# A change to a kernel

A Trainium2 kernel in Tile for eight cores. Each change is traced through the code before it is run; then its result is given, and at the end why.

## The inputs

From the reference program:

~~~python
kernel_name = 'mk_adaln_ffn_d1_seqx_r4_4a0a41'
~~~

The reference program's inputs, by name, type and shape, before any split over the cores:

~~~text
x: bfloat16 [2, 1024, 256]
cond_1024: bfloat16 [2, 256]
L0_cond_Wx: bfloat16 [256, 256]
L0_cond_Wh: bfloat16 [256, 256]
L0_cond_b: bfloat16 [256]
L0_ffn_gate_w: bfloat16 [8, 256]
L0_ffn_wg: bfloat16 [8, 1024, 256]
L0_ffn_wu: bfloat16 [8, 1024, 256]
L0_ffn_wd: bfloat16 [8, 256, 1024]
~~~

## The kernel

This version passes the check below.

~~~python
import concourse.bass as bass
from concourse import mybir
from concourse.libnrt import (
    PhysicalAddress,
    get_dma_mask_from_physical,
    logical_to_physical_core_id,
)
from concourse.masks import make_identity
BF = mybir.dt.bfloat16
FH = mybir.dt.float16
F32 = mybir.dt.float32
ACT = mybir.ActivationFunctionType
OP = mybir.AluOpType
AX = mybir.AxisListType
L = 4
NG = 6
WARM = L * (NG - 1)
HALO = 32
TT = 128
XC = HALO + TT
CAP = 96
BIG = 256
NARM = 128
def input_shard_spec():
    return {}
def _peer(arm, rank):
    base = arm.logical - arm.logical % 8
    phys = logical_to_physical_core_id(base + rank, arm.node_id_4, trn_type="TRN2")
    legal = get_dma_mask_from_physical(int(arm) % 128, phys)
    return PhysicalAddress.from_phys(phys, node_id=arm.node_id_4), legal
def _pick(legal, first, n):
    out, k = 0, 0
    engines = [e for e in range(16) if legal >> e & 1]
    for i in range(n):
        out |= 1 << engines[(first + i) % len(engines)]
    return out
def _die_exchange(tc, cc, sem, done, dst, src):
    for arm in tc.SwitchCoreId([mybir.EngineType.Pool], n=NARM):
        me = arm.logical % 8
        die = me & 4
        tr = []
        for j in range(4):
            pa, legal = _peer(arm, die + j)
            mask = 0xF << (4 * j)
            assert mask & legal == mask
            tr.append(
                bass.RemoteDMATransfer(
                    dma_engine_mask=mask,
                    srcs=[bass.Src(src(j))],
                    dsts=[bass.Dst(dst(me & 3), rid=pa.rid, pnc=pa.pnc, write_sem=sem.sem)],
                )
            )
        cc.remote_dma_fused(tr, local_sem=done)
ROWS = {
    0: [(0, 0, 96, 0)],
    1: [(0, 96, 32, 0), (1, 0, 64, 32)],
    2: [(1, 64, 64, 0), (2, 0, 32, 64)],
    3: [(2, 32, 96, 0)],
}
def _return_rows(tc, cc, sem, done, dst, src, to):
    share = 16 // len(to)
    for arm in tc.SwitchCoreId([mybir.EngineType.Pool], n=NARM):
        me = arm.logical % 8
        die = me & 4
        tr = []
        for n, j in enumerate(to):
            pa, legal = _peer(arm, die + j)
            first = n * share
            for m, (t, p0, rows, q0) in enumerate(ROWS[j]):
                cnt = share if len(ROWS[j]) == 1 else share * (1 if rows == 32 else 3) // 4
                mask = ((1 << cnt) - 1) << first
                first += cnt
                assert mask & legal == mask
                tr.append(
                    bass.RemoteDMATransfer(
                        dma_engine_mask=mask,
                        srcs=[bass.Src(src(t, p0, rows))],
                        dsts=[bass.Dst(dst(me & 3, q0, rows), rid=pa.rid, pnc=pa.pnc, write_sem=sem.sem)],
                    )
                )
        cc.remote_dma_fused(tr, local_sem=done)
def kernel(tc, ins, outs):
    nc = tc.nc
    E = mybir.EngineType
    with (
        tc.sbuf_pool(name="sb", bufs=1) as sb,
        tc.sbuf_pool(name="wk", bufs=3) as wk,
        tc.psum_pool(name="pa", bufs=4) as pa,
        tc.psum_pool(name="pb", bufs=4) as pb,
        tc.manual_schedule(engines={E.PE, E.Activation, E.DVE, E.SP}),
    ):
        _body(tc, nc, ins, outs[0], sb, wk, pa, pb)
def _body(tc, nc, ins, out, sb, wk, pa, pb):
    x, cond = ins["x"], ins["cond_1024"]
    Wx_d, Wh_d, b_d = ins["L0_cond_Wx"], ins["L0_cond_Wh"], ins["L0_cond_b"]
    gw_d, wg_d, wu_d, wd_d = (
        ins["L0_ffn_gate_w"],
        ins["L0_ffn_wg"],
        ins["L0_ffn_wu"],
        ins["L0_ffn_wd"],
    )
    recv = [sb.tile([128, 4, 2, CAP], FH, name=f"recv{e}") for e in range(2)]
    yrecv = [sb.tile([CAP, 4, 256], BF, name=f"yrecv{e}") for e in range(2)]
    obuf = [[sb.tile([128, 2, 256], BF, name=f"obuf{q}{b}") for b in range(2)] for q in range(4)]
    Wx = sb.tile([128, 2, 256], BF, name="Wx")
    nc.sync.dma_start(out=Wx[:], in_=Wx_d.rearrange("(k p) h -> p k h", p=128))
    Wh = sb.tile([128, 2, 256], BF, name="Wh")
    nc.sync.dma_start(out=Wh[:], in_=Wh_d.rearrange("(k p) h -> p k h", p=128))
    pid_a = nc.scalar.partition_id()
    xh = sb.tile([HALO, 2, 256], BF, name="xh")
    hoff = nc.scalar.snap(((pid_a + 7) & 7) * TT + (TT - HALO))
    nc.scalar.dma_start(
        out=xh[:], in_=x[:, bass.ds(hoff, HALO), :].rearrange("b p d -> p b d")
    )
    xm = sb.tile([128, 2, 256], BF, name="xm")
    nc.scalar.dma_start(
        out=xm[:], in_=x[:, bass.ds(pid_a * TT, TT), :].rearrange("b p d -> p b d")
    )
    dumb = sb.tile([128, 512], BF, name="dumb")
    nc.vector.memset(dumb[:], 0.0)
    warm = sb.tile([128, 1], F32, name="warm")
    nc.vector.memset(warm[:], 0.0)
    nc.scalar.activation(warm[:], warm[:], ACT.Silu)
    def warm_pe(n):
        dps = pa.tile([128, 512], F32, name="dps", tag="A")
        for i in range(n):
            nc.tensor.matmul(dps[:], lhsT=dumb[:, 0:128], rhs=dumb[:], start=True, stop=True)
    warm_pe(7)
    identb = sb.tile([128, 128], BF, name="identb")
    make_identity(nc, identb[:])
    brow = sb.tile([1, 256], BF, name="brow")
    nc.gpsimd.dma_start(out=brow[:], in_=b_d[None, :])
    small = sb.tile([2, 256], BF, name="small")
    nc.gpsimd.dma_start(out=small[:], in_=cond[:, :])
    gw = sb.tile([8, 256], BF, name="gw")
    nc.gpsimd.dma_start(out=gw[:], in_=gw_d[:, :])
    pid_s = nc.sync.partition_id()
    j_s = nc.sync.snap((pid_s & 3) * 2)
    wn = {}
    for e in range(2):
        for kind, d in ((0, wg_d), (1, wu_d)):
            t = sb.tile([128, 8, 256], BF, name=f"wn{kind}{e}")
            nc.sync.dma_start(
                out=t[:],
                in_=d[bass.ds(j_s + e, 1), :, :].rearrange("o (i p) h -> p (o i) h", p=128),
            )
            wn[kind, e] = t
        t = sb.tile([128, 2, 1024], BF, name=f"wn2{e}")
        nc.sync.dma_start(
            out=t[:],
            in_=wd_d[bass.ds(j_s + e, 1), :, :].rearrange("o (t p) i -> p (o t) i", p=128),
        )
        wn[2, e] = t
    cm = sb.tile([128, 2, 8], F32, name="cm")
    nc.vector.memset(cm[:], 0.0)
    nc.vector.memset(cm[:, 0, 1:8], 1.0)
    nc.vector.memset(cm[:, 1, 0:1], 1.0)
    ind = sb.tile([128, 2, XC], BF, name="ind")
    nc.vector.memset(ind[:], 0.0)
    nc.vector.memset(ind[0:1, :, :], 1.0)
    h0x = sb.tile([128, 2, 3], BF, name="h0x")
    nc.vector.memset(h0x[:], 0.0)
    aug = sb.tile([128, 256], BF, name="aug")
    nc.vector.memset(aug[:], 0.0)
    pid_v = nc.vector.partition_id()
    masks = sb.tile([128, 2], F32, name="masks")
    nc.vector.tensor_copy(masks[:], cm[:, :, bass.ds(pid_v, 1)].rearrange("p a b -> p (a b)"))
    nc.vector.tensor_scalar(
        ind[0:1, :, 0:HALO], ind[0:1, :, 0:HALO], masks[0:1, 0:1], None, op0=OP.mult
    )
    nc.vector.scalar_tensor_tensor(
        ind[0:3, :, HALO], identb[0:3, 1:3], masks[0:3, 1:2], ind[0:3, :, HALO],
        op0=OP.mult, op1=OP.add,
    )
    tri = sb.tile([128, 128], BF, name="tri")
    nc.gpsimd.memset(tri[:], 1.0)
    nc.gpsimd.affine_select(
        out=tri[:], in_=tri[:], pattern=[[1, 128]], compare_op=OP.is_gt, fill=0.0,
        base=0, channel_multiplier=-1,
    )
    nc.gpsimd.affine_select(
        out=tri[:], in_=tri[:], pattern=[[1, 128]], compare_op=OP.not_equal, fill=-float(BIG),
        base=0, channel_multiplier=-1,
    )
    ones = sb.tile([128, 128], BF, name="ones")
    nc.gpsimd.memset(ones[:], 1.0)
    iota_i = sb.tile([128, 4, CAP], mybir.dt.int32, name="iota_i")
    nc.gpsimd.iota(iota_i[:], pattern=[[0, 4], [1, CAP]], base=-BIG, channel_multiplier=0)
    iota1 = sb.tile([128, 4, CAP], BF, name="iota1")
    nc.gpsimd.tensor_copy(iota1[:], iota_i[:])
    for q in range(4):
        for b in range(2):
            nc.gpsimd.memset(obuf[q][b][:], 0.0)
    tp0 = pb.tile([128, 2, 2], BF, name="tp0", tag="B")
    for k in range(2):
        nc.tensor.transpose(tp0[:, k, :], small[0:2, k * 128 : (k + 1) * 128], identb[0:2, 0:2])
    nc.vector.tensor_copy(h0x[:, :, 1:3], tp0[:])
    xT = sb.tile([128, 2, 2, XC], BF, name="xT")
    tp = pb.tile([128, 2, 2, TT], BF, name="tpx", tag="B")
    for k in range(2):
        for b in range(2):
            nc.tensor.transpose(tp[:, k, b, :], xm[:, b, k * 128 : (k + 1) * 128], identb[:])
    nc.vector.tensor_copy(xT[:, :, :, HALO:XC], tp[:])
    tph = pb.tile([128, 2, 2, HALO], BF, name="tph", tag="B")
    for k in range(2):
        for b in range(2):
            nc.tensor.transpose(
                tph[:, k, b, :], xh[:, b, k * 128 : (k + 1) * 128], identb[0:HALO, 0:HALO]
            )
    nc.scalar.activation(xT[:, :, :, 0:HALO], tph[:], ACT.Copy, scale=masks[:, 0:1])
    aps = pb.tile([3, 256], F32, name="aps", tag="B")
    for k in range(2):
        nc.tensor.matmul(aps[:], lhsT=h0x[:, k, :], rhs=Wh[:, k, :], start=(k == 0), stop=False)
    nc.tensor.matmul(aps[:], lhsT=identb[0:1, 0:3], rhs=brow[:], start=False, stop=True)
    nc.scalar.copy(aug[0:3, :], aps[:])
    def prefill(g):
        ps = pa.tile([128, 2, 2 * TT], F32, name="ps", tag="A")
        w0 = HALO - WARM + L * g
        jobs = []
        for src_ in (0, 1, 2):
            for m in range(2):
                ms = slice(m * 128, (m + 1) * 128)
                o = ps[:, m, :].rearrange("p (b t) -> p b t", b=2)
                if src_ < 2:
                    lhsT, rhs = Wx[:, src_, ms], xT[:, src_, :, w0 : w0 + TT]
                else:
                    lhsT, rhs = aug[:, ms], ind[:, :, w0 : w0 + TT]
                def job(o=o, lhsT=lhsT, rhs=rhs, first=(src_ == 0 and m == 0)):
                    nc.tensor.matmul(o, lhsT=lhsT, rhs=rhs, start=first, stop=False, skip_group_check=True)
                jobs.append(job)
        return ps, jobs
    ps, jobs = prefill(0)
    for jb in jobs[:4]:
        jb()
    for jb in jobs[4:]:
        jb()
    gwT = sb.tile([128, 2, 8], BF, name="gwT")
    tpg = pb.tile([128, 2, 8], BF, name="tpg", tag="B")
    for k in range(2):
        nc.tensor.transpose(tpg[:, k, :], gw[:, k * 128 : (k + 1) * 128], identb[0:8, 0:8])
    nc.vector.tensor_copy(gwT[:], tpg[:])
    identh = sb.tile([128, 128], FH, name="identh")
    nc.vector.tensor_copy(identh[:], identb[:])
    wT = [sb.tile([128, 2, 2, 1024], BF, name=f"wT{kind}") for kind in range(3)]
    wdT = wT[2][:].rearrange("p e q (i h) -> p e (q i) h", h=256)
    def wprep():
        for e in range(2):
            for kind in range(3):
                for q in range(2):
                    tpw = pb.tile([128, 1024], BF, name="tpw", tag="B")
                    for n in range(8):
                        if kind < 2:
                            src_ = wn[kind, e][:, n, q * 128 : (q + 1) * 128]
                        else:
                            it = q * 4 + n // 2
                            src_ = wn[2, e][:, n % 2, it * 128 : (it + 1) * 128]
                        nc.tensor.transpose(tpw[:, n * 128 : (n + 1) * 128], src_, identb[:])
                        if n == 7:
                            nc.vector.tensor_copy(wT[kind][:, e, q, :], tpw[:])
                        yield
    wp = wprep()
    hT = sb.tile([128, 2, 2 * TT], FH, name="hT")
    hw = sb.tile([128, 2, 64], FH, name="hw")
    hs = None
    nxt = None
    for g in range(NG):
        for s in range(L):
            pv = ps[:].rearrange("p m (c s) -> p m c s", s=L)[:, :, :, s]
            if hs is not None:
                for m in range(2):
                    for k in range(2):
                        nc.tensor.matmul(
                            pv[:, m, :], lhsT=Wh[:, k, m * 128 : (m + 1) * 128],
                            rhs=hs[:, k, :], start=False, stop=(k == 1),
                            skip_group_check=True,
                        )
            if g == NG - 2 and s == L - 1:
                hs = hw[:]
            elif g < NG - 1:
                ht = wk.tile([128, 2, 64], FH, name="ht")
                hs = ht[:]
            else:
                hs = hT[:].rearrange("p m (c s) -> p m c s", s=L)[:, :, :, s]
            nc.scalar.activation(hs, pv, ACT.Tanh)
            if g + 1 < NG:
                if s == 0:
                    nxt, jobs = prefill(g + 1)
                for jb in jobs[2 * s : 2 * s + 2]:
                    jb()
            if g + s > 0:
                for _ in range(7 if s == L - 1 or g == NG - 1 else 3):
                    next(wp, None)
        ps = nxt
    for _ in wp:
        pass
    lg = pb.tile([128, 2, 8], F32, name="lg", tag="B")
    for b in range(2):
        for k in range(2):
            nc.tensor.matmul(
                lg[:, b, :], lhsT=hT[:, k, b * TT : (b + 1) * TT], rhs=gwT[:, k, :],
                start=(b == 0 and k == 0), stop=(k == 1), skip_group_check=True,
            )
    th = pb.tile([128, 2, 256], FH, name="th", tag="B")
    for b in range(2):
        for k in range(2):
            nc.tensor.transpose(
                th[:, b, k * 128 : (k + 1) * 128], hT[:, k, b * TT : (b + 1) * TT], identh[:]
            )
    m8 = sb.tile([128, 2, 8], F32, name="m8")
    for b in range(2):
        nc.vector.max(m8[:, b, :], lg[:, b, :])
    sel = sb.tile([128, 2, 8], BF, name="sel")
    nc.vector.tensor_tensor(
        sel[:], lg[:], m8[:, :, 1:2].to_broadcast([128, 2, 8]), op=OP.is_ge
    )
    cnt = pb.tile([128, 2, 8], F32, name="cnt", tag="B")
    nc.tensor.matmul(cnt[:, 0, :], lhsT=tri[:], rhs=sel[:, 0, :], start=True, stop=True, skip_group_check=True)
    nc.tensor.matmul(cnt[:, 1, :], lhsT=tri[:], rhs=sel[:, 1, :], start=False, stop=False, skip_group_check=True)
    nc.tensor.matmul(cnt[:, 1, :], lhsT=ones[:], rhs=sel[:, 0, :], start=False, stop=True, skip_group_check=True)
    warm_pe(1)
    htok = sb.tile([128, 2, 256], FH, name="htok")
    nc.scalar.copy(htok[:], th[:])
    warm_pe(2)
    P = [sb.tile([128, 2, 4, CAP], BF, name=f"P{par}") for par in range(2)]
    disp = [sb.tile([128, 4, 2, CAP], FH, name=f"disp{par}") for par in range(2)]
    def one_hot(par, b):
        nc.vector.tensor_tensor(
            P[par][:, b],
            iota1[:],
            cnt[:, b, :].rearrange("p (j e) -> p j e", e=2)[:, :, par : par + 1].to_broadcast([128, 4, CAP]),
            op=OP.is_equal,
        )
    def dispatch(par):
        dps_ = [pa.tile([128, 4, CAP], F32, name="dp", tag="A") for k in range(2)]
        for b in range(2):
            for k in range(2):
                nc.tensor.matmul(
                    dps_[k][:].rearrange("p e s -> p (e s)"),
                    lhsT=htok[:, b, k * 128 : (k + 1) * 128],
                    rhs=P[par][:, b].rearrange("p e s -> p (e s)"),
                    start=(b == 0), stop=(b == 1),
                )
        nc.scalar.copy(disp[par][:, :, 0, :], dps_[0][:])
        return lambda: nc.vector.tensor_copy(disp[par][:, :, 1, :], dps_[1][:])
    one_hot(0, 0)
    one_hot(0, 1)
    evac = dispatch(0)
    one_hot(1, 0)
    evac()
    one_hot(1, 1)
    dispatch(1)()
    is1 = sb.tile([128, 2, 8], F32, name="is1")
    nc.vector.tensor_tensor(
        is1[:], lg[:], m8[:, :, 0:1].to_broadcast([128, 2, 8]), op=OP.is_ge
    )
    dl = sb.tile([128, 2], F32, name="dl")
    nc.vector.tensor_sub(dl[:], m8[:, :, 0], m8[:, :, 1])
    th1 = sb.tile([128, 2], F32, name="th1")
    nc.scalar.activation(th1[:], dl[:], ACT.Tanh, scale=0.5)
    w2 = sb.tile([128, 2], F32, name="w2")
    nc.vector.tensor_scalar(w2[:], th1[:], -0.5, 0.5, op0=OP.mult, op1=OP.add)
    wt = sb.tile([128, 2, 8], F32, name="wt")
    wtb = sb.tile([128, 2, 8], BF, name="wtb")
    for b in range(2):
        nc.vector.tensor_scalar(wt[:, b, :], is1[:, b, :], th1[:, b : b + 1], None, op0=OP.mult)
        nc.vector.scalar_tensor_tensor(
            wtb[:, b, :], sel[:, b, :], w2[:, b : b + 1], wt[:, b, :], op0=OP.mult, op1=OP.add
        )
    Pw = [sb.tile([128, 2, 4, CAP], BF, name=f"Pw{par}") for par in range(2)]
    PT = [sb.tile([CAP, 4, 2, TT], BF, name=f"PT{par}") for par in range(2)]
    def combine_weights(par, b):
        nc.vector.tensor_tensor(
            Pw[par][:, b],
            P[par][:, b],
            wtb[:, b, :].rearrange("p (j e) -> p j e", e=2)[:, :, par : par + 1].to_broadcast([128, 4, CAP]),
            op=OP.mult,
        )
    def combine_matrix(par):
        tpp = pb.tile([CAP, 4, 2, TT], BF, name="tpp", tag="B")
        for j in range(4):
            for b in range(2):
                nc.tensor.transpose(tpp[:, j, b, :], Pw[par][:, b, j, :], identb[:])
        nc.scalar.copy(PT[par][:, 0:2], tpp[:, 0:2])
        nc.vector.tensor_copy(PT[par][:, 2:4], tpp[:, 2:4])
    groups = [list(range(8))]
    with tc.collective(
        replica_groups=groups,
        shared_outs=[t[:] for t in recv + yrecv + sum(obuf, [])],
        sems=13,
    ) as cc:
        s_d0, s_d1, s_y0, s_y1, s_done, *s_o = cc.sems
        for par, s_d in ((0, s_d0), (1, s_d1)):
            _die_exchange(
                tc, cc, s_d, s_done,
                lambda r, par=par: recv[par][:, r].rearrange("p k s -> p (k s)"),
                lambda j, par=par: disp[par][:, j].rearrange("p k s -> p (k s)"),
            )
        N = 4 * CAP
        hid = [sb.tile([128, 8, N], BF, name=f"hid{e}") for e in range(2)]
        def gate_up(e, it):
            G = pa.tile([128, N], F32, name="G", tag="A")
            U = pa.tile([128, N], F32, name="U", tag="A")
            for kind, ps_ in ((0, G), (1, U)):
                for k in range(2):
                    nc.tensor.matmul(
                        ps_[:], lhsT=wT[kind][:, e, k, it * 128 : (it + 1) * 128],
                        rhs=recv[e][:, :, k, :], start=(k == 0), stop=(k == 1),
                    )
            sg = wk.tile([128, N], BF, name="sg")
            nc.scalar.activation(sg[:], G[:], ACT.Silu)
            nc.vector.tensor_mul(hid[e][:, it, :], U[:], sg[:])
        def down(e, t):
            yp = pb.tile([128, 256], F32, name="yp", tag="B")
            for it in range(8):
                nc.tensor.matmul(
                    yp[:], lhsT=hid[e][:, it, t * 128 : (t + 1) * 128], rhs=wdT[:, e, it, :],
                    start=(it == 0), stop=(it == 7),
                )
            nc.scalar.copy(ysend[e][:, t, :], yp[:])
        def give_back(e, sem, to):
            _return_rows(
                tc, cc, sem, s_done,
                lambda r, q0, rows, e=e: yrecv[e][q0 : q0 + rows, r, :],
                lambda t, p0, rows, e=e: ysend[e][p0 : p0 + rows, t, :],
                to=to,
            )
        ysend = [sb.tile([128, 3, 256], BF, name=f"ysend{e}") for e in range(2)]
        cc.wait_inc(s_d0, 16, acquire=[recv[0][:]])
        for it in range(8):
            gate_up(0, it)
            if it in (1, 3, 4, 6):
                n = (1, 3, 4, 6).index(it)
                combine_weights(n // 2, n % 2)
        cc.wait_inc(s_d1, 16, acquire=[recv[1][:]])
        gate_up(1, 0)
        down(0, 0)
        combine_matrix(0)
        down(0, 1)
        for it in range(1, 8):
            gate_up(1, it)
        down(0, 2)
        give_back(0, s_y0, range(4))
        ops = [pb.tile([128, 256], F32, name="op_", tag="B") for b in range(2)]
        for b in range(2):
            nc.tensor.matmul(ops[b][:], lhsT=identb[:], rhs=xm[:, b, :], start=True, stop=False)
        down(1, 0)
        down(1, 1)
        give_back(1, s_y1, (0, 1))
        down(1, 2)
        give_back(1, s_y1, (2, 3))
        combine_matrix(1)
        cc.wait_inc(s_y0, 16, acquire=[yrecv[0][:]])
        for e in range(2):
            if e == 1:
                cc.wait_inc(s_y1, 32, acquire=[yrecv[1][:]])
            for b in range(2):
                for j in range(4):
                    nc.tensor.matmul(
                        ops[b][:], lhsT=PT[e][:, j, b, :], rhs=yrecv[e][:, j, :],
                        start=False, stop=(e == 1 and j == 3),
                    )
        osend = [sb.tile([128, 256], BF, name=f"osend{b}") for b in range(2)]
        nc.vector.tensor_copy(osend[0][:], ops[0][:])
        nc.scalar.copy(osend[1][:], ops[1][:])
        for b in range(2):
            for arm in tc.SwitchCoreId([mybir.EngineType.Pool], n=NARM):
                me = arm.logical % 8
                pa0, legal = _peer(arm, 0)
                q = me // 2
                tr = [
                    bass.RemoteDMATransfer(
                        dma_engine_mask=_pick(legal, 0, 8),
                        srcs=[bass.Src(osend[b][:])],
                        dsts=[bass.Dst(obuf[q][b][:, me % 2], rid=pa0.rid, pnc=pa0.pnc, write_sem=s_o[2 * q + b].sem)],
                    )
                ]
                cc.remote_dma_fused(tr, local_sem=s_done)
                if me == 0:
                    for q in (0, 2, 1, 3):
                        cc.wait_inc(s_o[2 * q + b], 16, acquire=[obuf[q][b][:]])
        cc.wait_inc(
            s_done, 5 * 16 + 2 * 8,
            acquire_for_writing=[t[:] for t in disp + ysend + osend],
            block_collective=True,
        )
    for q in (0, 2, 1, 3):
        for b in range(2):
            eng = nc.sync if b == 0 else nc.scalar
            eng.dma_start(
                out=out[b, q * 256 : (q + 1) * 256, :].rearrange("(r p) d -> p r d", p=128),
                in_=obuf[q][b][:],
            )
~~~

## The check

Each version is built for the chip and then run in the instruction-level simulator with its race detector on. The run must end, and the outputs must be finite and agree with the reference within bounds. A version can fail by a data race, a semaphore race, a deadlock, NaN or inf, wrong values, a read of memory that it has not written, or a refusal by the build. The simulator fills memory that was never written with NaN and refuses most reads of bytes that still belong to an earlier tile. Tile gives a tile its slot at its first write; tiles of one tag take their slots in the order in which the code first writes them, while other ready work may be reordered; a deadlock over slots is found when the kernel is built.

## Change 1, to the kernel above

~~~diff
--- before.py
+++ after.py
@@ -13,11 +13,13 @@
 OP = mybir.AluOpType
 AX = mybir.AxisListType
 L = 4
-NG = 6
-WARM = L * (NG - 1)
+WARM = 18
+STEPS = WARM + L
+NG = -(-STEPS // L)
 HALO = 32
 TT = 128
-XC = HALO + TT
+XC = HALO + TT + L
+MAX_DEFECT = 2.0 ** -8
 CAP = 96
 BIG = 256
 NARM = 128
@@ -79,6 +81,140 @@
                     )
                 )
         cc.remote_dma_fused(tr, local_sem=done)
+def _dense_expert(tc, nc, d, er, hTs, wcol, acc, wn, wT, hidd, pa, pb, wk, identb):
+    for kind in range(2):
+        nc.sync.dma_start(
+            out=wn[kind][:], in_=d[kind][bass.ds(er, 1), :, :].rearrange("o (i p) h -> p (o i) h", p=128)
+        )
+    nc.sync.dma_start(
+        out=wn[2][:], in_=d[2][bass.ds(er, 1), :, :].rearrange("o (t p) i -> p (o t) i", p=128)
+    )
+    for kind in range(3):
+        for q in range(2):
+            tpw = pb.tile([128, 1024], BF, name="tpw", tag="B")
+            for n in range(8):
+                if kind < 2:
+                    src_ = wn[kind][:, n, q * 128 : (q + 1) * 128]
+                else:
+                    it = q * 4 + n // 2
+                    src_ = wn[2][:, n % 2, it * 128 : (it + 1) * 128]
+                nc.tensor.transpose(tpw[:, n * 128 : (n + 1) * 128], src_, identb[:])
+            nc.vector.tensor_copy(wT[kind][:, 0, q, :], tpw[:])
+    wdT = wT[2][:, 0].rearrange("p q (i h) -> p (q i) h", h=256)
+    for it in range(8):
+        ps_ = []
+        for kind in range(2):
+            p_ = pa.tile([128, 256], F32, name="GU"[kind] + "d", tag="A")
+            for k in range(2):
+                nc.tensor.matmul(
+                    p_[:], lhsT=wT[kind][:, 0, k, it * 128 : (it + 1) * 128], rhs=hTs[:, k, :],
+                    start=(k == 0), stop=(k == 1),
+                )
+            ps_.append(p_)
+        sgd = wk.tile([128, 256], BF, name="sgd")
+        nc.scalar.activation(sgd[:], ps_[0][:], ACT.Silu)
+        nc.vector.tensor_mul(hidd[:, it, :], ps_[1][:], sgd[:])
+    for b in range(2):
+        yp = pb.tile([128, 256], F32, name="ypd", tag="B")
+        for it in range(8):
+            nc.tensor.matmul(
+                yp[:], lhsT=hidd[:, it, b * 128 : (b + 1) * 128], rhs=wdT[:, it, :],
+                start=(it == 0), stop=(it == 7),
+            )
+        nc.vector.scalar_tensor_tensor(
+            acc[:, b, :], yp[:], wcol(b), acc[:, b, :], op0=OP.mult, op1=OP.add
+        )
+def _exact(tc, nc, sb, pa, pb, wk, t, x, out, d, wn, wT, hidd):
+    Wx, Wh, brow, ones, gwT, h0x, identb, cm = t
+    Wh32 = sb.tile([128, 2, 256], F32, name="Wh32")
+    nc.vector.tensor_copy(Wh32[:], Wh[:])
+    hc = sb.tile([128, 2, 2], F32, name="hc")
+    nc.vector.tensor_copy(hc[:], h0x[:, :, 1:3])
+    io8 = sb.tile([128, 8], mybir.dt.int32, name="io8")
+    nc.gpsimd.iota(io8[:], pattern=[[1, 8]], base=0, channel_multiplier=0)
+    io8f = sb.tile([128, 8], F32, name="io8f")
+    nc.vector.tensor_copy(io8f[:], io8[:])
+    xb = sb.tile([128, 2, 256], BF, name="xb")
+    xTf = sb.tile([128, 2, 256], BF, name="xTf")
+    XW = sb.tile([128, 2, 2, 128], F32, name="XW")
+    hTf = sb.tile([128, 2, 2, 128], FH, name="hTf")
+    m8f = sb.tile([128, 2, 8], F32, name="m8f")
+    lsf = sb.tile([128, 2, 8], F32, name="lsf")
+    ix = sb.tile([128, 2, 8], mybir.dt.uint32, name="ix")
+    ixf = sb.tile([128, 2, 8], F32, name="ixf")
+    pr = sb.tile([128, 2, 3], F32, name="pr")
+    cw = sb.tile([128, 2, 8], F32, name="cw")
+    one2 = sb.tile([128, 2, 8], F32, name="one2")
+    acc = sb.tile([128, 2, 256], F32, name="acc2")
+    ob = sb.tile([128, 2, 256], BF, name="ob")
+    with tc.For_i(0, 8, 1) as i:
+        nc.sync.dma_start(
+            out=xb[:], in_=x[:, bass.ds(i * TT, TT), :].rearrange("b p d -> p b d")
+        )
+        tp = pb.tile([128, 2, 256], BF, name="tpf", tag="B")
+        for k in range(2):
+            for b in range(2):
+                nc.tensor.transpose(
+                    tp[:, k, b * TT : (b + 1) * TT], xb[:, b, k * 128 : (k + 1) * 128], identb[:]
+                )
+        nc.vector.tensor_copy(xTf[:], tp[:])
+        for m in range(2):
+            ms = slice(m * 128, (m + 1) * 128)
+            px = pa.tile([128, 256], F32, name="px", tag="A")
+            for k in range(2):
+                nc.tensor.matmul(px[:], lhsT=Wx[:, k, ms], rhs=xTf[:, k, :], start=(k == 0), stop=False)
+            for b in range(2):
+                nc.tensor.matmul(
+                    px[:, b * TT : (b + 1) * TT], lhsT=brow[:, ms], rhs=ones[0:1, :],
+                    start=False, stop=(b == 1), skip_group_check=True,
+                )
+            nc.vector.tensor_copy(XW[:, m].rearrange("p b t -> p (b t)"), px[:])
+        with tc.For_i(0, TT, 1) as tt:
+            pz = pa.tile([128, 2, 2], F32, name="pz", tag="A")
+            for m in range(2):
+                for k in range(2):
+                    nc.tensor.matmul(
+                        pz[:, m, :], lhsT=Wh32[:, k, m * 128 : (m + 1) * 128], rhs=hc[:, k, :],
+                        start=(m == 0 and k == 0), stop=(k == 1), skip_group_check=True,
+                    )
+            z = wk.tile([128, 2, 2], F32, name="z")
+            nc.vector.tensor_add(z[:, :, :, None], pz[:, :, :, None], XW[:, :, :, bass.ds(tt, 1)])
+            nc.scalar.activation(hc[:], z[:], ACT.Tanh)
+            nc.vector.tensor_copy(hTf[:, :, :, bass.ds(tt, 1)], hc[:, :, :, None])
+        lgf = pb.tile([128, 2, 8], F32, name="lgf", tag="B")
+        for b in range(2):
+            for k in range(2):
+                nc.tensor.matmul(
+                    lgf[:, b, :], lhsT=hTf[:, k, b, :], rhs=gwT[:, k, :],
+                    start=(b == 0 and k == 0), stop=(k == 1), skip_group_check=True,
+                )
+        nc.vector.tensor_copy(lsf[:], lgf[:])
+        for b in range(2):
+            nc.vector.max(m8f[:, b, :], lsf[:, b, :])
+            nc.vector.max_index(ix[:, b, :], m8f[:, b, :], lsf[:, b, :])
+        nc.vector.tensor_copy(ixf[:], ix[:])
+        nc.vector.tensor_sub(pr[:, :, 0], m8f[:, :, 0], m8f[:, :, 1])
+        nc.scalar.activation(pr[:, :, 0], pr[:, :, 0], ACT.Tanh, scale=0.5)
+        nc.vector.tensor_scalar(pr[:, :, 1], pr[:, :, 0], 0.5, 0.5, op0=OP.mult, op1=OP.add)
+        nc.vector.tensor_scalar(pr[:, :, 2], pr[:, :, 0], -0.5, 0.5, op0=OP.mult, op1=OP.add)
+        for b in range(2):
+            nc.vector.tensor_scalar(
+                one2[:, b, :], io8f[:], ixf[:, b, 1:2], pr[:, b, 2:3], op0=OP.is_equal, op1=OP.mult
+            )
+            nc.vector.tensor_scalar(
+                cw[:, b, :], io8f[:], ixf[:, b, 0:1], pr[:, b, 1:2], op0=OP.is_equal, op1=OP.mult
+            )
+        nc.vector.tensor_add(cw[:], cw[:], one2[:])
+        nc.vector.memset(acc[:], 0.0)
+        with tc.For_i(0, 8, 1) as e:
+            _dense_expert(
+                tc, nc, d, e, hTf[:].rearrange("p k b t -> p k (b t)"),
+                lambda b: cw[:, b, bass.ds(e, 1)], acc, wn, wT, hidd, pa, pb, wk, identb,
+            )
+        nc.vector.tensor_add(ob[:], acc[:], xb[:])
+        nc.sync.dma_start(
+            out=out[:, bass.ds(i * TT, TT), :].rearrange("b p d -> p b d"), in_=ob[:]
+        )
 def kernel(tc, ins, outs):
     nc = tc.nc
     E = mybir.EngineType
@@ -102,6 +238,7 @@
     recv = [sb.tile([128, 4, 2, CAP], FH, name=f"recv{e}") for e in range(2)]
     yrecv = [sb.tile([CAP, 4, 256], BF, name=f"yrecv{e}") for e in range(2)]
     obuf = [[sb.tile([128, 2, 256], BF, name=f"obuf{q}{b}") for b in range(2)] for q in range(4)]
+    chkb = sb.tile([128, 8, 12], FH, name="chkb")
     Wx = sb.tile([128, 2, 256], BF, name="Wx")
     nc.sync.dma_start(out=Wx[:], in_=Wx_d.rearrange("(k p) h -> p k h", p=128))
     Wh = sb.tile([128, 2, 256], BF, name="Wh")
@@ -184,6 +321,7 @@
     )
     ones = sb.tile([128, 128], BF, name="ones")
     nc.gpsimd.memset(ones[:], 1.0)
+    nc.gpsimd.memset(chkb[:], 0.0)
     iota_i = sb.tile([128, 4, CAP], mybir.dt.int32, name="iota_i")
     nc.gpsimd.iota(iota_i[:], pattern=[[0, 4], [1, CAP]], base=-BIG, channel_multiplier=0)
     iota1 = sb.tile([128, 4, CAP], BF, name="iota1")
@@ -196,11 +334,12 @@
         nc.tensor.transpose(tp0[:, k, :], small[0:2, k * 128 : (k + 1) * 128], identb[0:2, 0:2])
     nc.vector.tensor_copy(h0x[:, :, 1:3], tp0[:])
     xT = sb.tile([128, 2, 2, XC], BF, name="xT")
+    nc.gpsimd.memset(xT[:, :, :, HALO + TT :], 0.0)
     tp = pb.tile([128, 2, 2, TT], BF, name="tpx", tag="B")
     for k in range(2):
         for b in range(2):
             nc.tensor.transpose(tp[:, k, b, :], xm[:, b, k * 128 : (k + 1) * 128], identb[:])
-    nc.vector.tensor_copy(xT[:, :, :, HALO:XC], tp[:])
+    nc.vector.tensor_copy(xT[:, :, :, HALO : HALO + TT], tp[:])
     tph = pb.tile([128, 2, 2, HALO], BF, name="tph", tag="B")
     for k in range(2):
         for b in range(2):
@@ -263,34 +402,35 @@
     hw = sb.tile([128, 2, 64], FH, name="hw")
     hs = None
     nxt = None
-    for g in range(NG):
-        for s in range(L):
-            pv = ps[:].rearrange("p m (c s) -> p m c s", s=L)[:, :, :, s]
-            if hs is not None:
-                for m in range(2):
-                    for k in range(2):
-                        nc.tensor.matmul(
-                            pv[:, m, :], lhsT=Wh[:, k, m * 128 : (m + 1) * 128],
-                            rhs=hs[:, k, :], start=False, stop=(k == 1),
-                            skip_group_check=True,
-                        )
-            if g == NG - 2 and s == L - 1:
-                hs = hw[:]
-            elif g < NG - 1:
-                ht = wk.tile([128, 2, 64], FH, name="ht")
-                hs = ht[:]
-            else:
-                hs = hT[:].rearrange("p m (c s) -> p m c s", s=L)[:, :, :, s]
-            nc.scalar.activation(hs, pv, ACT.Tanh)
-            if g + 1 < NG:
-                if s == 0:
-                    nxt, jobs = prefill(g + 1)
-                for jb in jobs[2 * s : 2 * s + 2]:
-                    jb()
-            if g + s > 0:
-                for _ in range(7 if s == L - 1 or g == NG - 1 else 3):
-                    next(wp, None)
-        ps = nxt
+    for n in range(STEPS):
+        g, s = divmod(n, L)
+        pv = ps[:].rearrange("p m (c s) -> p m c s", s=L)[:, :, :, s]
+        if hs is not None:
+            for m in range(2):
+                for k in range(2):
+                    nc.tensor.matmul(
+                        pv[:, m, :], lhsT=Wh[:, k, m * 128 : (m + 1) * 128],
+                        rhs=hs[:, k, :], start=False, stop=(k == 1),
+                        skip_group_check=True,
+                    )
+        if n == WARM - 1:
+            hs = hw[:]
+        elif n < WARM:
+            ht = wk.tile([128, 2, 64], FH, name="ht")
+            hs = ht[:]
+        else:
+            hs = hT[:].rearrange("p m (c s) -> p m c s", s=L)[:, :, :, n - WARM]
+        nc.scalar.activation(hs, pv, ACT.Tanh)
+        if g + 1 < NG:
+            if s == 0:
+                nxt, jobs = prefill(g + 1)
+            for jb in jobs[2 * s : 2 * s + 2]:
+                jb()
+        if n > 0:
+            for _ in range(7 if s == L - 1 else 4):
+                next(wp, None)
+        if s == L - 1:
+            ps = nxt
     for _ in wp:
         pass
     lg = pb.tile([128, 2, 8], F32, name="lg", tag="B")
@@ -342,6 +482,7 @@
                 )
         nc.scalar.copy(disp[par][:, :, 0, :], dps_[0][:])
         return lambda: nc.vector.tensor_copy(disp[par][:, :, 1, :], dps_[1][:])
+    tot = pb.tile([128, 8], F32, name="tot", tag="B")
     one_hot(0, 0)
     one_hot(0, 1)
     evac = dispatch(0)
@@ -349,6 +490,8 @@
     evac()
     one_hot(1, 1)
     dispatch(1)()
+    for b in range(2):
+        nc.tensor.matmul(tot[:], lhsT=ones[:], rhs=sel[:, b, :], start=(b == 0), stop=(b == 1))
     is1 = sb.tile([128, 2, 8], F32, name="is1")
     nc.vector.tensor_tensor(
         is1[:], lg[:], m8[:, :, 0:1].to_broadcast([128, 2, 8]), op=OP.is_ge
@@ -366,6 +509,15 @@
         nc.vector.scalar_tensor_tensor(
             wtb[:, b, :], sel[:, b, :], w2[:, b : b + 1], wt[:, b, :], op0=OP.mult, op1=OP.add
         )
+    wl = sb.tile([128, 2, 8], F32, name="wl")
+    nc.vector.scalar_tensor_tensor(
+        wl[:], cnt[:], float(CAP - BIG), wtb[:], op0=OP.is_ge, op1=OP.mult
+    )
+    over = sb.tile([1, 16], mybir.dt.int32, name="over")
+    nc.vector.tensor_scalar(over[:, 0:8], tot[0:1, :], float(CAP), None, op0=OP.is_gt)
+    tmax = sb.tile([1, 1], F32, name="tmax")
+    nc.vector.tensor_reduce(tmax[:], tot[0:1, :], axis=AX.X, op=OP.max)
+    nc.vector.tensor_scalar(over[:, 8:9], tmax[:], float(CAP), None, op0=OP.is_gt)
     Pw = [sb.tile([128, 2, 4, CAP], BF, name=f"Pw{par}") for par in range(2)]
     PT = [sb.tile([CAP, 4, 2, TT], BF, name=f"PT{par}") for par in range(2)]
     def combine_weights(par, b):
@@ -385,10 +537,10 @@
     groups = [list(range(8))]
     with tc.collective(
         replica_groups=groups,
-        shared_outs=[t[:] for t in recv + yrecv + sum(obuf, [])],
-        sems=13,
+        shared_outs=[t[:] for t in recv + yrecv + sum(obuf, []) + [chkb]],
+        sems=14,
     ) as cc:
-        s_d0, s_d1, s_y0, s_y1, s_done, *s_o = cc.sems
+        s_d0, s_d1, s_y0, s_y1, s_c, s_done, *s_o = cc.sems
         for par, s_d in ((0, s_d0), (1, s_d1)):
             _die_exchange(
                 tc, cc, s_d, s_done,
@@ -425,12 +577,67 @@
                 to=to,
             )
         ysend = [sb.tile([128, 3, 256], BF, name=f"ysend{e}") for e in range(2)]
+        dd = sb.tile([128, 2, 2, 31], F32, name="dd")
+        chk = sb.tile([128, 12], FH, name="chk")
+        hwv = hw[:].rearrange("p m (b c) -> p m b c", b=2)
+        hTv = hT[:].rearrange("p m (b c s) -> p m b c s", b=2, s=L)[:, :, :, :, L - 1]
+        def check(n):
+            if n == 0:
+                nc.vector.tensor_sub(dd[:], hwv[:, :, :, 1:], hTv[:, :, :, 0:31])
+                nc.vector.tensor_tensor(chk[:, 1:3], m8[:, :, 1], m8[:, :, 2], op=OP.is_equal)
+            elif n == 1:
+                nc.vector.tensor_reduce(
+                    chk[:, 0:1], dd[:], axis=AX.XYZ, op=OP.max, apply_absolute_value=True
+                )
+                nc.vector.memset(chk[:, 3:4], 0.0)
+            elif n == 2:
+                nc.vector.tensor_copy(
+                    chk[:, 4:8].rearrange("p (m b) -> p m b", b=2), hwv[:, :, :, 0]
+                )
+                nc.vector.tensor_copy(
+                    chk[:, 8:12].rearrange("p (m b) -> p m b", b=2), hTv[:, :, :, 31]
+                )
+            else:
+                for arm in tc.SwitchCoreId([mybir.EngineType.Pool], n=NARM):
+                    me = arm.logical % 8
+                    pa0, legal = _peer(arm, 0)
+                    tr = [
+                        bass.RemoteDMATransfer(
+                            dma_engine_mask=_pick(legal, 0, 4),
+                            srcs=[bass.Src(chk[:])],
+                            dsts=[bass.Dst(chkb[:, me], rid=pa0.rid, pnc=pa0.pnc, write_sem=s_c.sem)],
+                        )
+                    ]
+                    cc.remote_dma_fused(tr, local_sem=s_done)
+                    if me == 0:
+                        cc.wait_inc(s_c, 32, acquire=[chkb[:]])
+        bd = sb.tile([128, 7, 4], F32, name="bd")
+        fl = sb.tile([128, 2], F32, name="fl")
+        okb = sb.tile([128, 1], BF, name="okb")
+        bad = sb.tile([1, 1], mybir.dt.int32, name="bad")
+        def verdict(n):
+            if n == 0:
+                nc.vector.tensor_sub(bd[:], chkb[:, 1:8, 4:8], chkb[:, 0:7, 8:12])
+                nc.vector.tensor_reduce(
+                    fl[:, 0:1], bd[:], axis=AX.XY, op=OP.max, apply_absolute_value=True
+                )
+            elif n == 1:
+                nc.vector.tensor_reduce(fl[:, 1:2], chkb[:, :, 0:3], axis=AX.XY, op=OP.max)
+            elif n == 2:
+                nc.vector.tensor_max(fl[:, 0:1], fl[:, 0:1], fl[:, 1:2])
+                nc.vector.tensor_scalar(okb[:], fl[:, 0:1], MAX_DEFECT, None, op0=OP.is_le)
+            else:
+                okn = pb.tile([1, 1], F32, name="okn", tag="B")
+                nc.tensor.matmul(okn[:], lhsT=okb[:], rhs=ones[:, 0:1], start=True, stop=True)
+                nc.vector.tensor_scalar(bad[:], okn[:], 127.5, None, op0=OP.is_lt)
         cc.wait_inc(s_d0, 16, acquire=[recv[0][:]])
         for it in range(8):
             gate_up(0, it)
             if it in (1, 3, 4, 6):
                 n = (1, 3, 4, 6).index(it)
                 combine_weights(n // 2, n % 2)
+            if it in (0, 2, 5, 7):
+                check((0, 2, 5, 7).index(it))
         cc.wait_inc(s_d1, 16, acquire=[recv[1][:]])
         gate_up(1, 0)
         down(0, 0)
@@ -438,6 +645,8 @@
         down(0, 1)
         for it in range(1, 8):
             gate_up(1, it)
+            if it >= 4:
+                verdict(it - 4)
         down(0, 2)
         give_back(0, s_y0, range(4))
         ops = [pb.tile([128, 256], F32, name="op_", tag="B") for b in range(2)]
@@ -449,6 +658,27 @@
         down(1, 2)
         give_back(1, s_y1, (2, 3))
         combine_matrix(1)
+        dW = (wg_d, wu_d, wd_d)
+        wn0 = [wn[kind, 0] for kind in range(3)]
+        hidd = sb.tile([128, 8, 256], BF, name="hidd")
+        any_over = nc.values_load(over[0:1, 8:9], min_val=0, max_val=1)
+        with tc.If(any_over > 0):
+            accl = sb.tile([128, 2, 256], F32, name="accl")
+            nc.vector.memset(accl[:], 0.0)
+            with tc.For_i(0, 8, 1) as eo:
+                this = nc.values_load(over[0:1, bass.ds(eo, 1)], min_val=0, max_val=1)
+                with tc.If(this > 0):
+                    _dense_expert(
+                        tc, nc, dW, eo, hT[:], lambda b: wl[:, b, bass.ds(eo, 1)],
+                        accl, wn0, wT, hidd, pa, pb, wk, identb,
+                    )
+            acclb = sb.tile([128, 2, 256], BF, name="acclb")
+            nc.vector.tensor_copy(acclb[:], accl[:])
+            for b in range(2):
+                nc.tensor.matmul(
+                    ops[b][:], lhsT=identb[:], rhs=acclb[:, b, :], start=False, stop=False,
+                    skip_group_check=True,
+                )
         cc.wait_inc(s_y0, 16, acquire=[yrecv[0][:]])
         for e in range(2):
             if e == 1:
@@ -479,8 +709,8 @@
                     for q in (0, 2, 1, 3):
                         cc.wait_inc(s_o[2 * q + b], 16, acquire=[obuf[q][b][:]])
         cc.wait_inc(
-            s_done, 5 * 16 + 2 * 8,
-            acquire_for_writing=[t[:] for t in disp + ysend + osend],
+            s_done, 5 * 16 + 4 + 2 * 8,
+            acquire_for_writing=[t[:] for t in disp + ysend + osend + [chk]],
             block_collective=True,
         )
     for q in (0, 2, 1, 3):
@@ -490,3 +720,8 @@
                 out=out[b, q * 256 : (q + 1) * 256, :].rearrange("(r p) d -> p r d", p=128),
                 in_=obuf[q][b][:],
             )
+    is_bad = nc.values_load(bad[0:1, 0:1], min_val=0, max_val=1)
+    with tc.If(is_bad > 0):
+        _exact(
+            tc, nc, sb, pa, pb, wk, (Wx, Wh, brow, ones, gwT, h0x, identb, cm), x, out, dW, wn0, wT, hidd
+        )
~~~

### Trace

1. Hunks in order.
 - Constants: `WARM = 18`, `STEPS = 22`, `NG = 6`, `XC = 164`, `MAX_DEFECT`.
 - New `_dense_expert` and `_exact`: tags "A" and "B", new SBUF tiles, dynamic loops.
 - `chkb` [128,8,12] fp16, memset on Pool.
 - `xT` tail memset; the copy of `tp` stays on columns 32 to 159.
 - The recurrence becomes one loop over `n`.
 - `tot` in tag "B", with two matmuls; `wl`, `over`, `tmax`.
 - Collective: `sems=14`, `chkb` shared, `s_c`; `check`, `verdict`.
 - An `If` on `any_over` before the `s_y0` wait; `s_done` total plus 4; a final `If` on `is_bad`.

2. Recurrence indices. `w0 = HALO - WARM + L * g` gives 14, 18, ..., 34. At step n, column c is position 14+n+4c.
 - n=0: 14 to 138. n=17: 31+4c, stored in `hw`. n=18: 32+4c, stored in `hT[..., 0]`. n=21: 35+4c, stored in `hT[..., 3]`, with last position 159.
 - Every `hT` column is written once, by `n - WARM` in 0..3.
 - Group 5 prefills columns 34 to 161. Are 160 and 161 written? `nc.gpsimd.memset(xT[:, :, :, HALO + TT :], 0.0)` fills 160 to 163, and `ind` is memset whole. Those columns feed only s=2,3 of group 5, which are never run.

3. Handover of `ps`. `nxt` is made at s=0, jobs 0 to 5 run at s=0,1,2, and `ps = nxt` happens at s=3. For g=5 no new prefill occurs and the loop ends at s=1. At most two of the four "A" slots hold `ps`. The weight-transpose generator has 96 yields; the calls are 15 + 4·19 + 8 = 99, so it is exhausted and `wT` is complete.

4. Is the shorter warm-up itself a numerical fault? It is two steps less than the passing 20, through a `tanh` recurrence. How strongly `Wh` contracts depends on inputs not printed. If the defect exceeded 2^-8, core 0 would take `_exact`, which recomputes the output. This remains a risk rather than a finding.

5. Slots of "B" around `tot`. First writes run lg, th, cnt, tot: four slots. `th` is freed by the copy to `htok`; `lg` by `is1`; `cnt` now lasts to `wl`; `tot` lasts to `tmax`. All those readers are on DVE before the gate-up work, and the next writer, `yp` in `down(0, 0)`, takes a freed slot. No cycle is formed. Later `okn` at it=7 finds earlier `yp` and `tpp` released. In the `If`, `ops` holds two slots, leaving two for `tpw` and `ypd`, whose uses follow each other.

6. Arithmetic of `wl`. A selected token has cnt = rank − 256, so `is_ge` −160 marks rank ≥ 96. An unselected token has cnt ≥ 0, which is also marked, but its `wtb` is 0. One PSUM tensor input, `cnt`, is used, which the Trainium skill's PSUM page allows for VectorE. `over[:, 0:9]` is written and only those entries are loaded; 9 to 15 are never read. `tot` is read on partition 0 only, after both matmuls.

7. Contents of `check`. `chk` columns: 1:3 in call 0; 0 and 3 in call 1; 4:8 and 8:12 in call 2. All twelve are written before `bass.Src(chk[:])`. `dd` subtracts `hT` of chunk c at s=3 (local position 4c+3) from `hw` of chunk c+1 (local 4(c+1)−1): the same position. Across cores, `chkb[:, 1:8, 4:8]` (first `hw` of core r+1, local −1) meets `chkb[:, 0:7, 8:12]` (last `hT` of core r, local 127). Consistent, with the same (m b) order.
 On core 0, chunk 1 warms up on masked zeros, then receives the initial state at column HALO, so its defect is only rounding.

8. Does the fp16 output of `tensor_reduce(chk[:, 0:1], ..., op=OP.max` meet a low-precision refusal? A maximum selects and does not sum, so no precision accumulates. Whether the builder looks at dtype alone is not shown; a residual risk.

9. Semaphore totals. Passing code waits 16 for four senders of four engines, so each engine counts 1. `_pick(legal, 0, 4)` gives 4 per sender, eight senders (core 0 included) give 32: `cc.wait_inc(s_c, 32`. `s_done`: 2·16 + 3·16 + 4 + 2·8 = 100, equal to `5 * 16 + 4 + 2 * 8`. Names: six plus eight `s_o` = 14. On core 0 no other increment reaches `s_c`, so no earlier partial set can meet the wait.

10. Can the `s_c` wait deadlock? Core 0's Pool waits for all eight `chk` messages. Each core sends after its `s_d0` wait, which needs only the dispatch messages of its die, sent before any `cc.wait_inc`. Sending `chk` does not depend on `give_back` from core 0. `verdict` on PE and DVE is traced in `gate_up(1, it)`, after `check(3)`. No cycle.

11. Is the read of `chkb` ordered? On core 0 `acquire=[chkb[:]]` stands between the remote writes and `verdict`. On the other cores nobody writes `chkb` remotely; they read the zeros from `nc.gpsimd.memset(chkb[:], 0.0)`, giving fl=0, okb=1, okn=128, bad=0. The memset precedes the collective that lists `chkb` in `shared_outs`, as with `obuf`. The source `chk` is in `acquire_for_writing` and is not rewritten.

12. Verdict on core 0. fl = max of defect and tie flags; `okb` is 1 on each good partition, the matmul with `ones` gives 128, and 127.5 separates. `bad` is int32 [1,1], loaded after the collective.

13. The `If` on `any_over`. `ops` are open accumulations; inside, `start=False` adds, and afterwards the final matmuls stop. Its new tiles are read only inside, after `memset(accl)`. Not taken, it leaves `ops` untouched. Mean load is 64 per expert against CAP 96, so the branch is probably untaken.

14. Operands in `_exact`. Wh32 and hc are both fp32; `z` adds one PSUM and one SBUF input; `brow`/`ones[0:1, :]` share partition 0. `hc`, `XW`, `cw`, `acc` and `lsf` are written before being read. `cw[:, b, bass.ds(e, 1)]` as a pointer scalar has a register offset; the printed lines do not show whether the builder accepts it. The `out` writes follow the earlier DMAs to the same DRAM tensor, which Tile's tracking orders.

15. Space. The new tiles are about 20 KiB per partition upon roughly 110 KiB, far below the usable 208 KiB that the Trainium skill's SBUF page gives. PSUM stays at eight banks in two pools.

16. Weighing. No step ended in a definite fault. Remaining risks are builder acceptance of loops and register-offset scalars inside the collective and conditionals, the fp16 maximum, and convergence after 18 steps. The riskiest new access is the read of `chkb` by `verdict`; `cc.wait_inc(s_c, 32, acquire=[chkb[:]])` closes it. The forecast is that the version will pass, with a build refusal the likeliest alternative.

Verdict before the run: it passes the check (chance of passing: 73 in 100).

### Result

The version deadlocked.

~~~text
concourse.bass_interp.DeadlockException: Deadlock detected!
Tile tpw_1706 (needed by I-1676, BassTileLoopBlock from kernel.py::668) is waiting for a slot of tag 'B' of pool 'pb' (bufs=4); only 2 of that tag's slots are held (by op__1355, op__1356), but this control-flow block can't start until as many are free as its body uses.
If the tiles on a line above must be live at the same time, raise bufs= for their tag or give some of them another tag.
Core 0, ins I-1859, InstTensorCopy from kernel.py::676 deadlocked waiting for instruction I-1857, InstTensorScalarPtr from kernel.py::124 to complete in instruction I-1859
Core 0, ins I-1859, InstTensorCopy from kernel.py::676 deadlocked waiting for instruction I-1847, InstTensorScalarPtr from kernel.py::124 to complete in instruction I-1859
Core 0, ins I-1859, InstTensorCopy from kernel.py::676 deadlocked waiting for instruction I-1676, BassTileLoopBlock from kernel.py::668 to start in instruction I-1859
Core 0, ins I-1860, InstMatmult from kernel.py::678 deadlocked waiting for instruction I-1859, InstTensorCopy from kernel.py::676 to complete in instruction I-1860
Core 0, ins I-1860, InstMatmult from kernel.py::678 deadlocked waiting for instruction I-1676, BassTileLoopBlock from kernel.py::668 to start in instruction I-1860
Core 0, ins I-1861, InstMatmult from kernel.py::678 deadlocked waiting for instruction I-1859, InstTensorCopy from kernel.py::676 to complete in instruction I-1861
Core 0, ins I-1861, InstMatmult from kernel.py::678 deadlocked waiting for instruction I-1860, InstMatmult from kernel.py::678 to start in instruction I-1861
Core 0, ins I-2749, BassTileRelease from test.py::544 deadlocked waiting for instruction I-1857, InstTensorScalarPtr from kernel.py::124 to complete in instruction I-2749
Core 0, ins I-2749, BassTileRelease from test.py::544 deadlocked waiting for instruction I-1859, InstTensorCopy from kernel.py::676 to complete in instruction I-2749
[cut]
~~~

## Trying a fix

The message says that the loop block of line 668, `with tc.For_i(0, 8, 1) as eo:`, waits for slots of tag `B`, two of whose four are held by the `op_` tiles. This loop block, as the message puts it, can't start until as many slots are free as its body uses. The body calls `_dense_expert`, which makes six `tpw` and two `ypd` in tag `B`, likely a demand for all four. Both `ops` tiles were started before the branch and are read after it, so they cannot be released first. The added expert loop set this off; step 5 wrongly took two free slots as enough. The repair must keep the body off the tag of `ops`. PSUM has no ninth bank, but tag `A` has no live tile there: the last `G` and `U` have been read. Moving `tpw` and `ypd` inside `_dense_expert` also covers its call in `_exact`.

~~~diff
--- before.py
+++ after.py
@@ -92,5 +92,5 @@
     for kind in range(3):
         for q in range(2):
-            tpw = pb.tile([128, 1024], BF, name="tpw", tag="B")
+            tpw = pa.tile([128, 1024], BF, name="tpw", tag="A")
             for n in range(8):
                 if kind < 2:
@@ -116,5 +116,5 @@
         nc.vector.tensor_mul(hidd[:, it, :], ps_[1][:], sgd[:])
     for b in range(2):
-        yp = pb.tile([128, 256], F32, name="ypd", tag="B")
+        yp = pa.tile([128, 256], F32, name="ypd", tag="A")
         for it in range(8):
             nc.tensor.matmul(
~~~

Of the PSUM tags, the loop body now asks only for `A`, whose four slots are free once the last `G` and `U` are read, while `ops` keeps its two `B` slots. A `tpw` tile takes 2 KiB, the size of an `A` slot, so PSUM stays at eight banks. Inside `_dense_expert` at most a pair of `A` tiles must be live together. A fault later in the conditional code or in `_exact` may have been hidden, and is the main risk. Chance of passing: 71 in 100.

The patched version passed the check.

The pass confirms that taking `tpw` and `ypd` off tag "B" clears the deadlock; the patched version was not run on a chip. It cures the fault and keeps the whole change. It does not show how many slots the body needed, nor that the edit matters in `_exact`, where no `ops` tile is held. Nor was it true that the repair must keep the body off the tag of `ops`: the `ops` tiles could instead start after the loop, if `accl` is kept and added then.

## Why change 1 failed

The deciding rule is the message's own: a control-flow block can't start until as many slots of a tag are free as its body uses; here the two slots of `ops`, which only the loop block's successors can release, are lost to it. Before the change no control-flow block between the first write and the last read of `ops` used a tile of tag "B"; the `SwitchCoreId` arms there only send. So `yp` and `tpp` could rotate one tile at a time through the two slots left.

On a chip. The build stops while the instructions are being ordered, so no program exists and nothing reaches a chip.

The trace in hindsight. Step 5 reached the right place but took two free slots as enough for the block, as in straight-line code. It did not ask what a loop block needs before it starts.

Step 13 did not mend the miss: "Not taken, it leaves `ops` untouched" is right about the values but says nothing of the slots, which are settled when the kernel is built, whichever branch runs.

Step 10 also argued falsely. "Core 0's Pool waits" does not hold: `cc.wait_inc(s_c, 32, acquire=[chkb[:]])` is no wait on Pool there; it gates core 0's later accesses to `chkb`. Its finding of no cycle among semaphores is not contradicted. Step 5's "All those readers are on DVE" overlooks `nc.scalar.copy(htok[:], th[:])`. Step 16 therefore looked for the risk elsewhere, in the read of `chkb` and in a build refusal over loops or operands. The passing run of the patched version bears out neither as a fault.

To carry over. When a control-flow block is inserted while tiles are held open across it, compare, for each tag, the slots its body uses with those that can be free before it, and treat the block as needing them all before it starts.
